# DLRM tower: embedding gather, projections, pairwise Gram features, normalised layers, MLP

A Trainium2 kernel in raw Bass, and a series of changes to it. Each change is traced through the code, then its result is given.

The kernel handles 512 samples in four groups of 128. GpSimd gathers embedding rows, TensorE transposes, projects and multiplies them, ScalarE and VectorE copy PSUM out and normalise, and SyncE loads weights and stacks Gram blocks by DMA. Each engine runs its own program; TensorE, ScalarE and VectorE run theirs over ticks from `START` = -24 up to, but not including, `END` = 150, followed by a tail; a lag decides at which tick a step of a pair, quad, block or group is issued. Buffers such as `T`, `PF`, `gram`, `z`, `zm` and `zx` are reused across groups, most of them as two slots picked by `g % 2`. Only semaphores and each engine's own queue order the accesses.

## The inputs

The reference program's inputs, by name, type and shape:

~~~text
r_dense_t: float32 [512, 256]
ids: int32 [512, 26]
tbl_0: float32 [1250, 64]
tbl_1: float32 [12500, 64]
tbl_2: float32 [12500, 64]
tbl_3: float32 [1250, 64]
tbl_4: float32 [12500, 64]
tbl_5: float32 [1250, 64]
tbl_6: float32 [1250, 64]
tbl_7: float32 [1000, 64]
tbl_8: float32 [1250, 64]
tbl_9: float32 [1250, 64]
tbl_10: float32 [1000, 64]
tbl_11: float32 [1250, 64]
tbl_12: float32 [1250, 64]
tbl_13: float32 [1000, 64]
tbl_14: float32 [1000, 64]
tbl_15: float32 [125000, 64]
tbl_16: float32 [125000, 64]
tbl_17: float32 [1000, 64]
tbl_18: float32 [12500, 64]
tbl_19: float32 [1250, 64]
tbl_20: float32 [1250, 64]
tbl_21: float32 [1000, 64]
tbl_22: float32 [125000, 64]
tbl_23: float32 [12500, 64]
tbl_24: float32 [12500, 64]
tbl_25: float32 [1000, 64]
W_top1: float32 [768, 512]
b_top1: float32 [512]
W_top2: float32 [512, 256]
b_top2: float32 [256]
W_top3: float32 [256, 1]
L0_rec_Wd: float32 [128, 256]
L0_rec_gd: float32 [128]
L0_rec_bd: float32 [128]
L0_rec_Ws: float32 [128, 64]
L0_rec_gs: float32 [128]
L0_rec_bs: float32 [128]
L0_rec_Wsi: float32 [32, 26]
L0_rec_gsi: float32 [32]
L0_rec_bsi: float32 [32]
L0_rec_Wl: float32 [512, 528]
L0_rec_gl: float32 [512]
L0_rec_bl: float32 [512]
~~~

## The kernel

This version passes the check below. Parts that the changes do not touch are left out, as marked.

~~~python
from contextlib import ExitStack
import numpy as np
import concourse.bass as bass
from concourse import mybir
ALU = mybir.AluOpType
ACT = mybir.ActivationFunctionType
AX_X = mybir.AxisListType.X
F32 = mybir.dt.float32
BF16 = mybir.dt.bfloat16
I32 = mybir.dt.int32
P = 128
EPS = 1e-5
B = 512
NF = 26
D = 64
E = 128
PR = 32
DENSE = 256
OUT = 512
KEPT = 384
H1 = 512
H2 = 256
GROUP = 128
NG = B // GROUP
TILES = GROUP * NF // P
PAIRS = TILES // 2
HALF = TILES // 2
QS = 16
QUARTERS = GROUP // QS
BLOCKS = QUARTERS // 2
QUAD = 4 * D
ITEMS = 2 * PR + 3
SLOTS = QS // 4
NB = GROUP // 4
KC = PR // 8
ROW_ONE, ROW_S, ROW_XS = 32, 64, 96
ROWS_X = ROW_XS + 1
def span(k):
    return P * k // NF, (P * k + P - 1) // NF
SPANS = [span(k)[1] - span(k)[0] + 1 for k in range(HALF)]
AT = [sum(SPANS[:k]) for k in range(HALF)]
NSPAN = sum(SPANS)
# ... lines 43 to 50 left out
LAST_PAIR = [(QS * NF * (c + 1) - 1) // P for c in range(BLOCKS)]
FIRST_PAIR = [QS * NF * c // P for c in range(BLOCKS)]
STEPS = NG * PAIRS
QUADS = STEPS // 2
QUADS_AHEAD = 3
TICKS = 4
CHUNKS = [3, 0, 1, 2]
START, END = -24, 150
def pairs_at(tick, lag, n=STEPS):
    k, rest = divmod(tick - lag, TICKS)
    return [k] if rest == 0 and 0 <= k < n else []
def quads_at(tick, lag):
    return [k // 2 for k in pairs_at(tick, lag) if k % 2 == 0]
def blocks_at(tick, lag):
    return [BLOCKS * (k // PAIRS) + c for k in pairs_at(tick, lag) for c in range(BLOCKS) if LAST_PAIR[c] == k % PAIRS]
def groups_at(tick, lag, n=NG):
    return [g for g in range(n) if TICKS * PAIRS * (g + 1) + lag == tick]
def gram_entry(p, k):
    i, c = p % PR, KC * (p // PR) + k
    return None if i == c else (i, c) if i > c else (PR - 1 - i, PR - 1 - c)
STACKING = 16 * 4 * 4
ACT_PARTS = [(1, 1), (1, 2), (1, 3), (3, 2), (3, 3)]
POOL_PARTS = [(2, 0), (2, 1), (2, 2), (2, 3)]
DVE_PARTS = [(a, r) for a in range(4) for r in range(4) if (a, r) not in ACT_PARTS + POOL_PARTS]
EARLY = [slice(0, NB // 2), slice(NB // 2, NB - NB // 4)]
LATE = slice(NB - NB // 4, NB)
LATE_LOADS = 13
NTU, NPC = 2, 2
def wait_if_any(eng, semaphore, value):
    if value > 0:
        eng.wait_ge(semaphore, value)
def dlrm_tower(nc, t):
    ctx = ExitStack()
    with ctx:
        def sb(name, shape, dt=F32):
            return ctx.enter_context(nc.sbuf_tensor(name, shape, dt))
        def pb(name, shape):
            return ctx.enter_context(nc.psum_tensor(name, shape, F32))
        def sem(name):
            return ctx.enter_context(nc.semaphore(name))
# ... lines 91 to 105 left out
        T = sb("T", [P, GROUP // 2, ITEMS])
# ... lines 107 to 161 left out
        gg = sb("gg", [P, 4, KC])
        sel = sb("sel", [P, 2, KC, PR])
        fold = sb("fold", [P, KC, ROWS_X])
        fold_b = sb("fold_b", [P, KC, PR])
        foldx = sb("foldx", [PR, ROWS_X])
        gbsi = sb("gbsi", [PR, 2])
        mask = sb("mask", [P, KC], I32)
        glbl = sb("glbl", [P, 2, KEPT // P])
        w1 = sb("w1", [P, (KEPT + DENSE) // P, H1])
        wl_m = sb("wl_m", [P, KC])
        wlx_m = sb("wlx_m", [PR, 1])
        b1 = sb("b1", [P, H1 // P])
        b1_bl = sb("b1_bl", [P, H1 // P])
        b2_row = sb("b2_row", [1, H2])
        w2 = sb("w2", [P, H1 // P, H2])
        b2 = sb("b2", [P, H2 // P])
        w3 = sb("w3", [P, H2 // P])
        ones = sb("ones", [P, P])
        eps = sb("eps", [P, 1])
        warm = sb("warm", [P, 1])
        TU = [pb(f"tu{i}", [P, 512]) for i in range(NTU)]
        PC = [pb(f"pc{i}", [P, QS, PR]) for i in range(NPC)]
        PY = [pb(f"py{i}", [P, QS, PR]) for i in range(2)]
        PZ = pb("pz", [P, 512])
        PZv = PZ[:, 0:SLOTS * ITEMS].rearrange("p (b c) -> p c b", c=ITEMS)
        PF = pb("pf", [P, 512])
# ... lines 188 to 255 left out
        f_bn_ready = sem("f_bn_ready")
        f_mv_ready = sem("f_mv_ready")
        f_r_ready = sem("f_r_ready")
        znorm_ready = sem("znorm_ready")
        h1_sum_ready = sem("h1_sum_ready")
        stacked = [sem(f"stacked{i}") for i in range(2)]
        early_stacked = sem("early_stacked")
        late_stacked = sem("late_stacked")
        zx_late_ready = sem("zx_late_ready")
        wl_centred = sem("wl_centred")
        bl_done = sem("bl_done")
        b1_ready = sem("b1_ready")
        flat_done = sem("flat_done")
        f_sq_ready = sem("f_sq_ready")
        var_done = sem("var_done")
        sd_ready = sem("sd_ready")
        dense_sd_ready = sem("dense_sd_ready")
        f_raw_ready = sem("f_raw_ready")
        w1_ready = sem("w1_ready")
# ... lines 275 to 279 left out
        def last_flat(o):
            return PY[CHUNKS.index(o) % 2][:, :, :].rearrange("p b c -> p (b c)")[:, 0:P]
        variance = PY[0][:, :, :].rearrange("p b c -> p (b c)")[:, 2 * P:3 * P]
        def folded(g, a, r, columns):
            at = PR * (a % 2) + KC * r
            of = gram[PR * a:PR * a + PR, g % 2, at:at + KC, columns]
            row, k, column = of.ap
            return bass.AP(of.tensor, of.offset, [row, (NB * (PR - KC - 2 * KC * r), 2), k, column])
        def layer1(g, m):
            return PF[:, P * m:P * m + P] if g < NG - 1 else [*TU, *(c[:, :, :].rearrange("p b c -> p (b c)") for c in PC)][m][:, 0:P]
        def layer2(g, m):
            return PF[:, P * m:P * m + P] if g < NG - 1 else [PF, PZ][m][:, 0:P]
        def layer3(g):
            return PF[0:1, 0:GROUP] if g < NG - 1 else TU[0][0:1, 0:GROUP]
        block = ctx.enter_context(nc.Block())
        @block.sync
        def _(sp):
# ... lines 297 to 300 left out
            sp.dma_start(sel9[:, :, :], t["sel9"]).then_inc(l_nine, 16)
            sp.wait_ge(gathered[5], 32)
            for dst, src in ((wl, "wl"), (wlx, "wlx"), (gb, "gb"), (sel, "sel"), (gbsi, "gbsi"), (mask, "mask"),
                             (glbl, "glbl"), (w1, "w1"), (b1, "b1"), (w2, "w2"), (b2, "b2"), (b2_row, "b2_row"), (w3, "w3")):
                sp.dma_start(dst[tuple(slice(None) for _ in dst.shape)], t[src]).then_inc(l_late, 16)
            def stack(g, samples):
                sp.wait_ge(gram_ready, g * QUARTERS + samples.stop // SLOTS)
                wait_if_any(sp, f_done, g - 1)
                for a in range(4):
                    for r in range(4):
                        sp.dma_start(z[g % 2][PR * r:PR * r + PR, :, a, :, samples], folded(g, a, r, samples)).then_inc(stacked[g % 2], 16)
# ... lines 312 to 317 left out
        def _(pool):
            pool.memset(eps[:, :], EPS).then_inc(consts_ready, 1)
            pool.memset(ones[:, :], 1.0).then_inc(consts_ready, 1)
            pool.memset(mbd[:, :], 0.0).then_inc(consts_ready, 1)
            pool.memset(T[:, :, ITEMS - 1:ITEMS], 1.0).then_inc(consts_ready, 1)
            pool.memset(fold[:, :, :], 0.0).then_inc(consts_ready, 1)
            pool.memset(foldx[:, :], 0.0).then_inc(consts_ready, 1)
            for i in range(2):
                pool.memset(zx[i][:, :, :], 0.0).then_inc(consts_ready, 1)
            pool.wait_ge(consts_ready, 8)
            for i in range(2):
                pool.memset(zx[i][ROW_ONE:ROW_ONE + 1, :, :], 1.0).then_inc(consts_ready, 1)
            pool.wait_ge(consts_ready, 10)
            def gather(pairs):
                for pair in pairs:
                    g, j = divmod(pair, PAIRS)
                    if pair % 2 == 0:
                        wait_if_any(pool, t_done, pair // 2 + 1 - QUADS_AHEAD)
                    for half in range(2):
                        pool.indirect_dma_start(
                            emb[:, 2 * pair + half, :], None, t["tables"],
                            bass.IndirectOffsetOnAxis(ap=rows_at[:, 2 * g + half, j:j + 1], axis=0),
                        ).then_inc(gathered[pair], 16)
            pool.wait_ge(rows_ready, 1)
            gather(range(STEPS))
            last = NG - 1
            pool.wait_ge(f_done, last - 1)
            for samples in EARLY:
                pool.wait_ge(gram_ready, last * QUARTERS + samples.stop // SLOTS)
                for a in range(4):
                    for r in range(4):
                        i = pool.tensor_copy(z[last % 2][PR * r:PR * r + PR, :, a, :, samples], folded(last, a, r, samples))
                i.then_inc(early_stacked, 1)
            pool.wait_ge(gram_ready, NG * QUARTERS)
            for a, r in POOL_PARTS:
                i = pool.tensor_copy(z[last % 2][PR * r:PR * r + PR, :, a, :, LATE], folded(last, a, r, LATE))
            i.then_inc(late_stacked, 1)
# ... lines 355 to 360 left out
        def _(pe):
            def transposes(i):
                for half in range(2):
                    pe.wait_ge(gathered[2 * i + half], 32)
                    if half == 0:
                        wait_if_any(pe, multiplied, i + 1 - NTU)
# ... lines 367 to 414 left out
            def gram_products(m, half):
                pe.wait_ge(T_ready, 2 * m + half + 1)
                if m % BLOCKS == 0 and half == 0:
                    pe.wait_ge(xcol_ready, m // BLOCKS + 1)
                wait_if_any(pe, gram_ready, 2 * m + half)
                at = QS // 2 * (2 * (m % BLOCKS) + half)
                for b in range(SLOTS):
# ... lines 422 to 425 left out
                mm.then_inc(z_done, 1)
            def flat_layer(g, k):
                if k == 0:
                    pe.wait_ge(merged, g + 1)
                    pe.wait_ge(zx_xs_ready, g + 1)
                    wait_if_any(pe, y_ready, g)
                    if g == 0:
                        pe.wait_ge(d1_ready, H1 // P)
                        pe.wait_ge(wl5_ready, 1)
                        pe.wait_ge(wl_ready, KC)
                if k < KC:
                    pe.matmul(PF[:, :], zm[g % 2][:, k, :, :].rearrange("p a b -> p (a b)"), wl[:, k, :],
                              start=(k == 0), stop=False)
                else:
                    pe.wait_ge(linear_ready, g + 1)
                    pe.matmul(PF[:, :], zx[g % 2][0:ROWS_X, :, :].rearrange("p a b -> p (a b)"), wl5[0:ROWS_X, :],
                              start=False, stop=True).then_inc(f_done, 1)
            def z_transposes(g):
                pe.wait_ge(znorm_ready, g + 1)
                for c in range(KEPT // P):
                    mm = pe.transpose(PF[:, P * c:P * c + P], znorm[:, P * c:P * c + P], ident)
                mm.then_inc(tz_done, 1)
            def last_flat_layer(n):
                o = CHUNKS[n]
                if n == 0:
                    pe.wait_ge(merged, NG + 1)
                wait_if_any(pe, f_raw_ready, n - 1)
                for k in range(KC):
                    pe.matmul(last_flat(o), wl[:, k, P * o:P * o + P], zm[(NG - 1) % 2][:, k, :, :].rearrange("p a b -> p (a b)"),
                              start=(k == 0), stop=False)
                if n == 0:
                    pe.wait_ge(zx_xs_ready, NG)
                    pe.wait_ge(zx_late_ready, 2)
                pe.matmul(last_flat(o), wl5[0:ROWS_X, P * o:P * o + P], zx[(NG - 1) % 2][0:ROWS_X, :, :].rearrange("p a b -> p (a b)"),
                          start=False, stop=True).then_inc(flat_done, 1)
            def square_sums(n):
                o = CHUNKS[n]
                pe.wait_ge(f_sq_ready, n + 1)
                pe.wait_ge(f_raw_ready, OUT // P - 1)
                mm = pe.matmul(variance, ones[:, :], f_sq[:, o, :], start=(n == 0), stop=(n == OUT // P - 1), skip_group_check=True)
                if n == OUT // P - 1:
                    mm.then_inc(var_done, 1)
            def bias_rows():
                pe.wait_ge(l_late, 16 * LATE_LOADS)
                pe.wait_ge(wl5_ready, 1)
                for m in range(H1 // P):
                    for c in range(KEPT // P):
                        mm = pe.matmul(PF[:, m:m + 1], w1[:, c, P * m:P * m + P], glbl[:, 1, c:c + 1],
                                       start=(c == 0), stop=(c == KEPT // P - 1))
                mm.then_inc(bl_done, 1)
# ... lines 476 to 483 left out
            def mlp1(g, m):
                pe.wait_ge(zT_ready, g + 1)
                if g == 0 and m == 0:
                    pe.wait_ge(w1_ready, KEPT // P)
                for c in range(3):
                    mm = pe.matmul(layer1(g, m), w1[:, c, P * m:P * m + P], zT[:, c, :], start=(c == 0), stop=(c == 2))
                if m == H1 // P - 1:
                    mm.then_inc(m1_done, 1)
            def last_mlp1(c):
                pe.wait_ge(f_raw_ready, CHUNKS.index(c) + 1)
                for m in range(H1 // P):
                    pe.matmul(layer1(NG - 1, m), w1[:, c, P * m:P * m + P], f_raw[:, c, :], start=(c == 0), stop=False)
            def last_dense(m):
                pe.wait_ge(dense_sd_ready, m // 2 + 1)
                pe.matmul(layer1(NG - 1, m), ident, dense_sd[:, m, :], start=False, stop=True).then_inc(m1_done, 1)
            def last_bias2():
                pe.wait_ge(sd_ready, 1)
                pe.wait_ge(y_ready, NG - 1)
                for m in range(H2 // P):
                    pe.matmul(layer2(NG - 1, m), b2_row[0:1, P * m:P * m + P], sd[0:1, :], start=True, stop=False)
# ... lines 504 to 517 left out
            def mlp3(g):
                pe.wait_ge(h2_ready, g + 1)
                for c in range(H2 // P):
                    mm = pe.matmul(layer3(g), w3[:, c:c + 1], h2[:, c, :],
                                   start=(c == 0), stop=(c == H2 // P - 1))
                mm.then_inc(m3_done, 1)
            def bias_sums():
                pe.wait_ge(consts_ready, 2)
                pe.wait_ge(wsi_ready, 1)
                pe.matmul(PZ[:, 0:PR], ones[0:NF, :], wsi_rows[0:NF, 0, :], start=True, stop=True).then_inc(sc_done, 1)
            def spread_matrix():
                pe.wait_ge(l_proj, 16)
                pe.wait_ge(wsT_ready, 1)
                pe.transpose(TU[1][:, 0:P], wsT, ident).then_inc(wc_done, 1)
                pe.wait_ge(wc_ready, 1)
                pe.matmul(TU[1][:, P:2 * P], wc[:, :], wc[:, :], start=True, stop=True).then_inc(m_done, 1)
# ... lines 534 to 541 left out
            def x_transposes():
                pe.wait_ge(x_rows_ready, 1)
                for g in range(NG):
                    mm = pe.transpose(PF[:, GROUP * g:GROUP * (g + 1)], x_rows[:, g, :], ident)
                mm.then_inc(xt_done, 1)
            def x_sums():
                pe.wait_ge(xT_ready, 1)
                pe.matmul(PF[0:1, :], ones[:, 0:1], xT[:, :], start=True, stop=True).then_inc(xs_done, 1)
            def folded_weights():
                pe.wait_ge(fold_ready, 1)
                pe.wait_ge(wl_centred, 2)
                pe.wait_ge(xs_ready, 1)
                for k in range(KC):
                    pe.matmul(PF[0:ROWS_X, :], fold[:, k, :], wl[:, k, :], start=(k == 0), stop=False)
                pe.matmul(PF[0:ROWS_X, :], foldx[:, :], wlx[:, :], start=False, stop=True).then_inc(w5_done, 1)
            for tick in range(START, END):
                for g in groups_at(tick, 41, NG - 2):
                    flat_layer(g, 1)
                for g in groups_at(tick, 88, NG - 2):
                    mlp3(g)
# ... lines 562 to 586 left out
                    x_sums()
                if tick == -22:
                    spread_matrix()
                for m in blocks_at(tick, 12):
                    gram_products(m, 0)
                for g in groups_at(tick, 45, NG - 2):
                    flat_layer(g, 2)
                for g in groups_at(tick, 63, NG - 2):
                    mlp1(g, 0)
                if tick == 26:
                    folded_weights()
                if tick == 35:
                    bias_rows()
                for g in groups_at(tick, 69, NG - 2):
                    mlp1(g, 3)
                for g in groups_at(tick, 40, NG - 2):
                    flat_layer(g, 0)
                for i in quads_at(tick, -20):
                    transposes(i)
# ... lines 606 to 691 left out
        def _(act):
# ... lines 693 to 704 left out
            def embT_copy(i):
                act.wait_ge(t_done, i + 1)
                act.activation(embT[:, i % 2, :], TU[i % NTU][:, 0:QUAD], ACT.Copy).then_inc(embT_ready, 1)
            def u_spread(i):
                act.wait_ge(u_ms_ready, i + 1)
                act.activation(u_sd[:, i % 2, :], u_ms[:, i % 2, :], ACT.Sqrt).then_inc(u_sd_ready, 1)
            def c_copy(m):
                act.wait_ge(c_done, m + 1)
                wait_if_any(act, y_done, m - 1)
                act.activation(cs[:, m % 2, :, :], PC[m % NPC][:, :, :], ACT.Copy).then_inc(cs_ready, 1)
            def y_square(m):
                act.wait_ge(y_done, m + 1)
                for half in range(2):
                    act.activation(ysq[:, half, :, :], PY[half][:, :, :], ACT.Square,
                                   scale=float(PR) ** -0.5).then_inc(ysq_ready, 1)
            def y_spread(m):
                act.wait_ge(y_ms_ready, 2 * m + 2)
                act.activation(y_sd[:, m % 2, :, :], y_ms[:, m % 2, :, :], ACT.Sqrt, bias=eps[:, :]).then_inc(y_sd_ready, 1)
            def gram_copy(m, half):
                g, q = m // BLOCKS, 2 * (m % BLOCKS) + half
                act.wait_ge(z_done, 2 * m + half + 1)
                wait_if_any(act, stacked[g % 2], STACKING * (g // 2))
                act.activation(gram[:, g % 2, :, SLOTS * q:SLOTS * (q + 1)], PZv,
                               ACT.Copy).then_inc(gram_ready, 1)
            def x_columns(g):
                wait_if_any(act, z_done, g * QUARTERS)
                act.activation(T[:, :, 2 * PR:2 * PR + 2].rearrange("p (b h) s -> p b h s", h=2),
                               xT[:, GROUP * g:GROUP * (g + 1)].rearrange("p (h s b) -> p b h s", h=2, s=2), ACT.Copy).then_inc(xcol_ready, 1)
            def x_sums_copy(g):
                act.wait_ge(consts_ready, 10)
                act.wait_ge(xs_ready, 1)
                wait_if_any(act, f_done, g - 1)
                act.activation(zx[g % 2][ROW_XS:ROW_XS + 1, :, :].rearrange("p a b -> p (a b)"),
                               xs[ROW_XS:ROW_XS + 1, g, :, :].rearrange("p a b -> p (a b)"),
                               ACT.Copy).then_inc(zx_xs_ready, 1)
            def f_spread(g):
                act.wait_ge(f_mv_ready, g + 1)
                act.activation(f_sd[:, :], f_mv[:, 1:2], ACT.Sqrt, bias=eps[:, :]).then_inc(f_sd_ready, 1)
            def z_scaled(g):
                act.wait_ge(l_late, 16 * LATE_LOADS)
                act.wait_ge(tz_done, g + 1)
                for c in range(KEPT // P):
                    a = act.activation(zT[:, c, :], PF[:, P * c:P * c + P], ACT.Copy)
                a.then_inc(zT_ready, 1)
            def scale_w1(c):
                act.wait_ge(bl_done, 1)
                act.activation(w1[:, c, :], w1[:, c, :], ACT.Copy, scale=glbl[:, 0, c:c + 1]).then_inc(w1_ready, 1)
            def last_squares(n):
                act.wait_ge(f_raw_ready, n + 1)
                act.activation(f_sq[:, CHUNKS[n], :], f_raw[:, CHUNKS[n], :], ACT.Square, scale=float(OUT) ** -0.5).then_inc(f_sq_ready, 1)
            def last_sd():
                act.wait_ge(var_done, 1)
                act.activation(sd[:, :], variance, ACT.Sqrt, bias=eps[:, :]).then_inc(sd_ready, 1)
            def late_linear(g):
                for a in range(2):
                    of = gram[PR * a:PR * a + PR, g % 2, :, :]
                    act.activation(zx[g % 2][0:PR, a, :], of[:, 2 * PR + a % 2, :], ACT.Copy)
                    i = act.activation(zx[g % 2][ROW_S:ROW_S + PR, a, :], of[:, ITEMS - 1, :], ACT.Copy)
                i.then_inc(zx_late_ready, 1)
            def dense_copy(m):
                if m == 0:
                    act.wait_ge(b1_ready, 1)
                act.wait_ge(d1_done, m + 1)
                act.activation(dense1[:, m, :], PF[:, :], ACT.Identity, bias=b1_bl[:, m:m + 1]).then_inc(d1_ready, 1)
            def h1_relu(g):
                if g < NG - 1:
                    act.wait_ge(h1_sum_ready, g + 1)
                    act.activation(h1[:, :, :], h1[:, :, :], ACT.Relu).then_inc(h1_ready, 1)
                else:
                    for m in range(H1 // P):
                        act.wait_ge(m1_done, g + m + 1)
                        act.activation(h1[:, m, :], layer1(g, m), ACT.Relu).then_inc(h1_ready, 1)
            def scale_wl(k):
                act.wait_ge(w5_done, 1)
                act.wait_ge(fold_ready, 1)
                act.activation(wl[:, k, :], wl[:, k, :], ACT.Copy, scale=gg[:, 0, k:k + 1]).then_inc(wl_ready, 1)
            def h2_relu(g):
                act.wait_ge(m2_done, g + 1)
                for m in range(H2 // P):
                    if g < NG - 1:
                        a = act.activation(h2[:, m, :], layer2(g, m), ACT.Relu, bias=b2[:, m:m + 1])
                    else:
                        a = act.activation(h2[:, m, :], layer2(g, m), ACT.Relu)
                a.then_inc(h2_ready, 1)
            def y_copy(g):
                act.wait_ge(m3_done, g + 1)
                act.activation(y_row[0:1, GROUP * g:GROUP * (g + 1)], layer3(g),
                               ACT.Copy).then_inc(y_ready, 1)
            def xs_copy():
                act.wait_ge(xs_done, 1)
                act.activation(xs[ROW_XS:ROW_XS + 1, :, :, :].rearrange("p g a b -> p (g a b)"), PF[0:1, :],
                               ACT.Copy).then_inc(xs_ready, 1)
            def wl5_copy():
                act.wait_ge(w5_done, 1)
                act.activation(wl5[0:ROWS_X, :], PF[0:ROWS_X, :], ACT.Copy).then_inc(wl5_ready, 1)
            def late_stack(g, samples):
                act.wait_ge(gram_ready, QUARTERS * (g + 1))
                for a, r in ACT_PARTS:
                    i = act.activation(z[g % 2][PR * r:PR * r + PR, :, a, :, samples], folded(g, a, r, samples), ACT.Copy)
                i.then_inc(late_stacked, 1)
            def x_spread():
                act.wait_ge(x_done, 1)
                for g in range(NG):
                    a = act.activation(xsq[:, g, :], PF[:, E * g:E * g + E], ACT.Square, scale=float(E) ** -0.5,
                                       accum_out=x_ms[:, g:g + 1])
                a.then_inc(x_ms_ready, 1)
                act.wait_ge(x_ms_ready, 1)
                act.activation(x_sd[:, :], x_ms[:, :], ACT.Sqrt, bias=eps[:, :]).then_inc(x_sd_ready, 1)
            def x_scaled():
                act.wait_ge(l_comb, 16)
                act.wait_ge(xt_done, 1)
                act.activation(xT[:, :], PF[:, :], ACT.Identity, scale=gdbd[:, 0:1],
                               bias=gdbd[:, 1:2]).then_inc(xT_ready, 1)
            for tick in range(START, END):
                for k in pairs_at(tick, 32, KC):
                    scale_wl(k)
                for g in groups_at(tick, -38, NG - 1):
                    x_sums_copy(g)
                if tick == 1:
                    x_scaled()
                if tick == 30:
                    wl5_copy()
                if tick == 41:
                    for c in range(KEPT // P):
                        scale_w1(c)
                for m in pairs_at(tick, 44, H1 // P):
                    dense_copy(m)
                for m in blocks_at(tick, 17):
                    gram_copy(m, 1)
                for g in groups_at(tick, 75, NG - 2):
# ... lines 835 to 921 left out
        def _(dve):
            steps = [0]
            def chain(ins):
                steps[0] += 1
                ins.then_inc(dve_setup, 1)
                dve.wait_ge(dve_setup, steps[0])
# ... lines 928 to 948 left out
            def x_normalised():
                dve.wait_ge(x_sd_ready, 1)
                dve.reciprocal(x_r[:, :], x_sd[:, :]).then_inc(x_r_ready, 1)
                dve.wait_ge(x_r_ready, 1)
                dve.tensor_tensor(x_rows[:, :, :], PF[:, :].rearrange("p (g e) -> p g e", e=E),
                                  x_r[:, :].unsqueeze(2).to_broadcast([P, NG, E]), ALU.mult).then_inc(x_rows_ready, 1)
            def fold_weights():
                dve.wait_ge(l_late, 16 * LATE_LOADS)
                dve.wait_ge(consts_ready, 10)
                ga, gB, ba, bB = (gb[:, i, :] for i in range(4))
                chain(dve.tensor_tensor(gg[:, 0, :], ga, gB, ALU.mult))
                chain(dve.tensor_tensor(gg[:, 1, :], ga, bB, ALU.mult))
                chain(dve.tensor_tensor(gg[:, 2, :], gB, ba, ALU.mult))
                chain(dve.tensor_tensor(gg[:, 3, :], ba, bB, ALU.mult))
                chain(dve.tensor_tensor(fold_b[:, :, :], sel[:, 1, :, :],
                                        gg[:, 2, :].unsqueeze(2).to_broadcast([P, KC, PR]), ALU.mult))
                to = fold[:, :, ROW_S:ROW_S + PR]
                chain(dve.tensor_tensor(to, sel[:, 0, :, :], gg[:, 1, :].unsqueeze(2).to_broadcast([P, KC, PR]), ALU.mult))
                chain(dve.tensor_tensor(to, to, fold_b[:, :, :], ALU.add))
                chain(dve.tensor_scalar(fold[:, :, ROW_ONE:ROW_ONE + 1], gg[:, 3, :].unsqueeze(2), float(E), None,
                                        ALU.mult))
                chain(dve.tensor_scalar(foldx[:, 0:PR], ident[0:PR, 0:PR], gbsi[:, 0:1], None, ALU.mult))
                dve.tensor_copy(foldx[:, ROW_XS:ROW_XS + 1], gbsi[:, 1:2]).then_inc(fold_ready, 1)
            def first_layer_sums(g):
                dve.wait_ge(m1_done, g + 1)
                dve.wait_ge(d1_ready, H1 // P)
                wait_if_any(dve, m2_done, g)
                dve.tensor_tensor(h1[:, :, :], PF[:, :].rearrange("p (m b) -> p m b", b=GROUP),
                                  dense1[:, :, GROUP * g:GROUP * (g + 1)], ALU.add).then_inc(h1_sum_ready, 1)
            def centre_ws():
                dve.wait_ge(l_proj, 16)
                chain(dve.tensor_reduce(ws_m[:, :], wsT, AX_X, ALU.add))
                chain(dve.tensor_scalar(ws_m[:, :], ws_m[:, :], -1.0 / E, None, ALU.mult))
                dve.tensor_tensor(wsT, wsT, ws_m[:, :].to_broadcast([P, E]), ALU.add).then_inc(wsT_ready, 1)
            def centre_wsi():
                dve.wait_ge(l_comb, 16)
                chain(dve.tensor_reduce(wsi_m[:, :], wsi_rows, AX_X, ALU.add))
                chain(dve.tensor_scalar(wsi_m[:, :], wsi_m[:, :], -1.0 / PR, None, ALU.mult))
                dve.tensor_tensor(wsi_rows, wsi_rows, wsi_m[:, :].unsqueeze(2).to_broadcast([P, HALF, PR]),
                                  ALU.add).then_inc(wsi_ready, 1)
            def centre_wd():
                dve.wait_ge(l_dense, 32)
                chain(dve.tensor_reduce(wd_m[:, :], wdT[:, :, :], AX_X, ALU.add))
                chain(dve.tensor_scalar(wd_m[:, :], wd_m[:, :], -1.0 / E, None, ALU.mult))
                dve.tensor_tensor(wdT[:, :, :], wdT[:, :, :], wd_m[:, :].unsqueeze(2).to_broadcast([P, DENSE // P, E]),
                                  ALU.add).then_inc(wd_ready, 1)
            def gamma_weights():
                dve.wait_ge(wsT_ready, 1)
                dve.wait_ge(l_comb, 16)
                dve.tensor_tensor(wg[:, :], wsT, gs_b, ALU.mult).then_inc(wg_ready, 1)
            def u_sums(i):
                dve.wait_ge(v_done, i + 1)
                dve.tensor_tensor(prod[:, i % 2, :], TU[i % NTU][:, QUAD:2 * QUAD],
                                  emb[:, 4 * i:4 * i + 4, :].rearrange("p t d -> p (t d)"), ALU.mult).then_inc(multiplied, 1)
                dve.wait_ge(multiplied, i + 1)
                dve.tensor_reduce(u_sum[:, i % 2, :], prod[:, i % 2, :].rearrange("p (t d) -> p t d", d=D), AX_X,
                                  ALU.add).then_inc(u_sum_ready, 1)
                dve.wait_ge(u_sum_ready, i + 1)
                dve.tensor_scalar(u_ms[:, i % 2, :], u_sum[:, i % 2, :], 0.0, EPS, ALU.max, ALU.add).then_inc(u_ms_ready, 1)
            def scale_rows(i):
                dve.wait_ge(u_sd_ready, i + 1)
                dve.reciprocal(u_r[:, i % 2, :], u_sd[:, i % 2, :]).then_inc(u_r_ready, 1)
                dve.wait_ge(u_r_ready, i + 1)
                rows = emb[:, 4 * i:4 * i + 4, :]
                dve.tensor_tensor(rows, rows, u_r[:, i % 2, :].unsqueeze(2).to_broadcast([P, 4, D]),
                                  ALU.mult).then_inc(scaled, 1)
            def y_sums(m):
                for half in range(2):
                    dve.wait_ge(ysq_ready, 2 * m + half + 1)
                    dve.tensor_reduce(y_ms[:, m % 2, half, :], ysq[:, half, :, :], AX_X, ALU.add).then_inc(y_ms_ready, 1)
            def normalise(m):
                dve.wait_ge(y_sd_ready, m + 1)
                dve.reciprocal(y_r[:, m % 2, :, :], y_sd[:, m % 2, :, :]).then_inc(y_r_ready, 1)
                dve.wait_ge(y_r_ready, m + 1)
                at = QS * (m % BLOCKS)
                for half in range(2):
                    to = T[:, at + QS // 2 * half:at + QS // 2 * (half + 1), 0:2 * PR].rearrange("p b (s c) -> p b s c", s=2)
                    dve.tensor_tensor(to, PY[half][:, :, :].rearrange("p (b s) c -> p b s c", s=2),
                                      y_r[:, m % 2, half, :].rearrange("p (b s) -> p b s", s=2).unsqueeze(3)
                                      .to_broadcast([P, QS // 2, 2, PR]), ALU.mult).then_inc(T_ready, 1)
            def turn_and_choose(g, samples, n):
                dve.stream_shuffle(zm[g % 2][:, ::-1, :, samples].rearrange("p k a b -> p a k b"), z[g % 2][:, 1, :, :, samples],
                                   [PR - 1 - i for i in range(PR)]).then_inc(turned, 1)
                dve.wait_ge(turned, n)
                dve.copy_predicated(zm[g % 2][:, :, :, samples],
                                    mask[:, :].unsqueeze(2).unsqueeze(3).to_broadcast([P, KC, 4, samples.stop - samples.start]),
                                    z[g % 2][:, 0, :, :, samples].rearrange("p a k b -> p k a b")).then_inc(merged, 1)
            def merge(g):
                dve.wait_ge(stacked[g % 2], STACKING * (g // 2 + 1))
                turn_and_choose(g, slice(0, NB), g + 1)
            def early_merge():
                dve.wait_ge(early_stacked, 2)
                turn_and_choose(NG - 1, slice(0, LATE.start), NG)
            def late_merge():
                dve.wait_ge(late_stacked, 3)
                turn_and_choose(NG - 1, LATE, NG + 1)
            def centre_wl():
                dve.wait_ge(l_late, 16 * LATE_LOADS)
                chain(dve.tensor_reduce(wl_m[:, :], wl[:, :, :], AX_X, ALU.add))
                chain(dve.tensor_scalar(wl_m[:, :], wl_m[:, :], -1.0 / OUT, None, ALU.mult))
                dve.tensor_tensor(wl[:, :, :], wl[:, :, :], wl_m[:, :].unsqueeze(2).to_broadcast([P, KC, OUT]),
                                  ALU.add).then_inc(wl_centred, 1)
            def centre_wlx():
                chain(dve.tensor_reduce(wlx_m[:, :], wlx[:, :], AX_X, ALU.add))
                chain(dve.tensor_scalar(wlx_m[:, :], wlx_m[:, :], -1.0 / OUT, None, ALU.mult))
                dve.tensor_tensor(wlx[:, :], wlx[:, :], wlx_m[:, :].to_broadcast([PR, OUT]), ALU.add).then_inc(wl_centred, 1)
            def bias_of_bl():
                dve.wait_ge(bl_done, 1)
                dve.tensor_tensor(b1_bl[:, :], PF[:, 0:H1 // P], b1[:, :], ALU.add).then_inc(b1_ready, 1)
            def last_chunk(n):
                dve.wait_ge(flat_done, n + 1)
                dve.tensor_copy(f_raw[:, CHUNKS[n], :], last_flat(CHUNKS[n])).then_inc(f_raw_ready, 1)
            def scaled_dense(half):
                if half == 0:
                    dve.wait_ge(sd_ready, 1)
                ms = slice(2 * half, 2 * half + 2)
                dve.tensor_tensor(dense_sd[:, ms, :], dense1[:, ms, GROUP * (NG - 1):],
                                  sd[:, :].unsqueeze(1).to_broadcast([P, 2, GROUP]), ALU.mult).then_inc(dense_sd_ready, 1)
            def last_reciprocal():
                dve.reciprocal(r_row[:, :], sd[0:1, :]).then_inc(r_row_ready, 1)
            def last_y():
                dve.wait_ge(m3_done, NG)
                dve.wait_ge(r_row_ready, 1)
                dve.tensor_tensor(y_row[0:1, GROUP * (NG - 1):], layer3(NG - 1), r_row[:, :], ALU.mult).then_inc(y_ready, 1)
            def late_stack(g, samples):
                dve.wait_ge(gram_ready, QUARTERS * (g + 1))
                for a, r in DVE_PARTS:
                    i = dve.tensor_copy(z[g % 2][PR * r:PR * r + PR, :, a, :, samples], folded(g, a, r, samples))
                i.then_inc(late_stacked, 1)
            def z_stats(g):
                dve.wait_ge(f_done, g + 1)
                dve.bn_stats(f_bn[:, :], PF[:, :]).then_inc(f_bn_ready, 1)
                dve.wait_ge(f_bn_ready, g + 1)
                dve.bn_aggr(f_mv[:, :], f_bn[:, :]).then_inc(f_mv_ready, 1)
            def z_normalised(g):
                dve.wait_ge(f_sd_ready, g + 1)
                dve.reciprocal(f_r[:, :], f_sd[:, :]).then_inc(f_r_ready, 1)
                dve.wait_ge(f_r_ready, g + 1)
                dve.tensor_scalar(znorm[:, :], PF[:, 0:KEPT], f_mv[:, 0:1], f_r[:, :],
                                  ALU.subtract, ALU.mult).then_inc(znorm_ready, 1)
            def linear_features(g, a):
                if a == 0:
                    dve.wait_ge(gram_ready, (g + 1) * QUARTERS)
                    wait_if_any(dve, f_done, g - 1)
                of = gram[PR * a:PR * a + PR, g % 2, :, :]
                dve.tensor_copy(zx[g % 2][0:PR, a, :], of[:, 2 * PR + a % 2, :])
                i = dve.tensor_copy(zx[g % 2][ROW_S:ROW_S + PR, a, :], of[:, ITEMS - 1, :])
                if a == 3:
                    i.then_inc(linear_ready, 1)
            dve.wait_ge(l_ids, 16)
            dve.tensor_tensor(rows_at[:, :, :], ids.rearrange("p (h k) -> p h k", k=HALF),
                              bases.unsqueeze(1).to_broadcast([P, NG * TILES // HALF, HALF]),
                              ALU.add).then_inc(rows_ready, 1)
            for tick in range(START, END):
                for i in quads_at(tick, -15):
# ... lines 1104 to 1107 left out
                    y_sums(m)
                for k in pairs_at(tick, -18, HALF):
                    place(k)
                for g in groups_at(tick, 68, NG - 2):
                    first_layer_sums(g)
                if tick == -10:
                    x_normalised()
                if tick == -23:
                    centre_ws()
                for g in groups_at(tick, 6, NG - 1):
                    linear_features(g, 0)
                for g in groups_at(tick, 44, NG - 2):
                    z_stats(g)
                if tick == -18:
                    centre_wd()
                for g in groups_at(tick, 32, NG - 1):
                    merge(g)
                if tick == 6:
                    fold_weights()
                if tick == 10:
                    centre_wl()
                if tick == 18:
                    centre_wlx()
                if tick == 38:
                    bias_of_bl()
                for g in groups_at(tick, 7, NG - 1):
                    linear_features(g, 1)
                for g in groups_at(tick, 44, NG - 2):
                    z_normalised(g)
                for g in groups_at(tick, 9, NG - 1):
                    linear_features(g, 2)
                if tick == -19:
                    centre_wsi()
                for g in groups_at(tick, 10, NG - 1):
                    linear_features(g, 3)
                if tick == -3:
                    gamma_weights()
                for i in quads_at(tick, -12):
                    scale_rows(i)
                for m in blocks_at(tick, 2):
                    normalise(m)
            last = NG - 1
            end = BLOCKS * NG - 1
            u_sums(QUADS - 5)
            y_sums(end - 4)
            normalise(end - 4)
            scale_rows(QUADS - 5)
            first_layer_sums(1)
            u_sums(QUADS - 4)
            u_sums(QUADS - 3)
            linear_features(last - 1, 0)
            scale_rows(QUADS - 4)
            scale_rows(QUADS - 3)
            y_sums(end - 3)
            linear_features(last - 1, 1)
            normalise(end - 3)
            u_sums(QUADS - 2)
            scale_rows(QUADS - 2)
            y_sums(end - 2)
            normalise(end - 2)
            merge(last - 1)
            linear_features(last - 1, 2)
            u_sums(QUADS - 1)
            scale_rows(QUADS - 1)
            y_sums(end - 1)
            linear_features(last - 1, 3)
            normalise(end - 1)
            z_stats(last - 1)
            z_normalised(last - 1)
            y_sums(end)
            normalise(end)
            early_merge()
            late_stack(last, LATE)
            late_merge()
            first_layer_sums(2)
# ... lines 1183 to 1190 left out
def layouts(inputs):
# ... lines 1192 to 1208 left out
    out["comb_w"] = np.concatenate([wsi_rows.reshape(P, HALF * PR), in_span, np.tile(a["L0_rec_gs"], (P, 1)),
# ... lines 1210 to 1243 left out
def kernel(**inputs):
# ... lines 1245 to 1248 left out
    t = {k[:-5]: nc.dram_tensor(k, v.shape, mybir.dt.from_np(v.dtype), kind="ExternalInput").ap()
         for k, v in arrays.items()}
    t["out"] = nc.dram_tensor("y_dram", (B, 1), F32, kind="ExternalOutput").ap()
# ... lines 1252 to 1255 left out
~~~

## The check

Each version is built for the chip and then run in the instruction-level simulator with its race detector on. The run must end, and the outputs must be finite and agree with the reference within bounds. A version can fail by a data race (a PSUM bank conflict among them), a semaphore race, a deadlock, NaN or inf, wrong values, a read of memory that it has not written, or a refusal by the build. The simulator fills memory that was never written with NaN and refuses most reads of bytes that still belong to an earlier tile.

## Change 1, to the kernel above

~~~diff
--- before.py
+++ after.py
@@ -168,8 +168,8 @@
         mask = sb("mask", [P, KC], I32)
         glbl = sb("glbl", [P, 2, KEPT // P])
         w1 = sb("w1", [P, (KEPT + DENSE) // P, H1])
-        wl_m = sb("wl_m", [P, KC])
-        wlx_m = sb("wlx_m", [PR, 1])
+        wl_sum = sb("wl_sum", [P, KC + 1])
+        wl_m = sb("wl_m", [P, KC + 1])
         b1 = sb("b1", [P, H1 // P])
         b1_bl = sb("b1_bl", [P, H1 // P])
         b2_row = sb("b2_row", [1, H2])
@@ -262,7 +262,8 @@
         early_stacked = sem("early_stacked")
         late_stacked = sem("late_stacked")
         zx_late_ready = sem("zx_late_ready")
-        wl_centred = sem("wl_centred")
+        wl_summed = sem("wl_summed")
+        wl_m_ready = sem("wl_m_ready")
         bl_done = sem("bl_done")
         b1_ready = sem("b1_ready")
         flat_done = sem("flat_done")
@@ -432,7 +433,7 @@
                     if g == 0:
                         pe.wait_ge(d1_ready, H1 // P)
                         pe.wait_ge(wl5_ready, 1)
-                        pe.wait_ge(wl_ready, KC)
+                        pe.wait_ge(wl_ready, KC + 1)
                 if k < KC:
                     pe.matmul(PF[:, :], zm[g % 2][:, k, :, :].rearrange("p a b -> p (a b)"), wl[:, k, :],
                               start=(k == 0), stop=False)
@@ -549,7 +550,6 @@
                 pe.matmul(PF[0:1, :], ones[:, 0:1], xT[:, :], start=True, stop=True).then_inc(xs_done, 1)
             def folded_weights():
                 pe.wait_ge(fold_ready, 1)
-                pe.wait_ge(wl_centred, 2)
                 pe.wait_ge(xs_ready, 1)
                 for k in range(KC):
                     pe.matmul(PF[0:ROWS_X, :], fold[:, k, :], wl[:, k, :], start=(k == 0), stop=False)
@@ -593,7 +593,7 @@
                     flat_layer(g, 2)
                 for g in groups_at(tick, 63, NG - 2):
                     mlp1(g, 0)
-                if tick == 26:
+                if tick == 20:
                     folded_weights()
                 if tick == 35:
                     bias_rows()
@@ -777,7 +777,10 @@
             def scale_wl(k):
                 act.wait_ge(w5_done, 1)
                 act.wait_ge(fold_ready, 1)
-                act.activation(wl[:, k, :], wl[:, k, :], ACT.Copy, scale=gg[:, 0, k:k + 1]).then_inc(wl_ready, 1)
+                act.activation(wl[:, k, :], wl[:, k, :], ACT.Copy, scale=gg[:, 0, k:k + 1], accum_out=wl_sum[:, k:k + 1]).then_inc(wl_summed, 1)
+            def centre_wl(k):
+                act.wait_ge(wl_m_ready, 1)
+                act.activation(wl[:, k, :], wl[:, k, :], ACT.Identity, bias=wl_m[:, k:k + 1]).then_inc(wl_ready, 1)
             def h2_relu(g):
                 act.wait_ge(m2_done, g + 1)
                 for m in range(H2 // P):
@@ -796,7 +799,10 @@
                                ACT.Copy).then_inc(xs_ready, 1)
             def wl5_copy():
                 act.wait_ge(w5_done, 1)
-                act.activation(wl5[0:ROWS_X, :], PF[0:ROWS_X, :], ACT.Copy).then_inc(wl5_ready, 1)
+                act.activation(wl5[0:ROWS_X, :], PF[0:ROWS_X, :], ACT.Copy, accum_out=wl_sum[0:ROWS_X, KC:]).then_inc(wl5_ready, 1)
+            def centre_wl5():
+                act.wait_ge(wl_m_ready, 2)
+                act.activation(wl5[0:ROWS_X, :], wl5[0:ROWS_X, :], ACT.Identity, bias=wl_m[0:ROWS_X, KC:]).then_inc(wl_ready, 1)
             def late_stack(g, samples):
                 act.wait_ge(gram_ready, QUARTERS * (g + 1))
                 for a, r in ACT_PARTS:
@@ -816,8 +822,12 @@
                 act.activation(xT[:, :], PF[:, :], ACT.Identity, scale=gdbd[:, 0:1],
                                bias=gdbd[:, 1:2]).then_inc(xT_ready, 1)
             for tick in range(START, END):
-                for k in pairs_at(tick, 32, KC):
+                for k in pairs_at(tick, 28, KC):
                     scale_wl(k)
+                for k in pairs_at(tick, 46, KC):
+                    centre_wl(k)
+                if tick == 52:
+                    centre_wl5()
                 for g in groups_at(tick, -38, NG - 1):
                     x_sums_copy(g)
                 if tick == 1:
@@ -1042,16 +1052,13 @@
             def late_merge():
                 dve.wait_ge(late_stacked, 3)
                 turn_and_choose(NG - 1, LATE, NG + 1)
-            def centre_wl():
-                dve.wait_ge(l_late, 16 * LATE_LOADS)
-                chain(dve.tensor_reduce(wl_m[:, :], wl[:, :, :], AX_X, ALU.add))
-                chain(dve.tensor_scalar(wl_m[:, :], wl_m[:, :], -1.0 / OUT, None, ALU.mult))
-                dve.tensor_tensor(wl[:, :, :], wl[:, :, :], wl_m[:, :].unsqueeze(2).to_broadcast([P, KC, OUT]),
-                                  ALU.add).then_inc(wl_centred, 1)
-            def centre_wlx():
-                chain(dve.tensor_reduce(wlx_m[:, :], wlx[:, :], AX_X, ALU.add))
-                chain(dve.tensor_scalar(wlx_m[:, :], wlx_m[:, :], -1.0 / OUT, None, ALU.mult))
-                dve.tensor_tensor(wlx[:, :], wlx[:, :], wlx_m[:, :].to_broadcast([PR, OUT]), ALU.add).then_inc(wl_centred, 1)
+            def wl_means(n):
+                if n == 0:
+                    dve.wait_ge(wl_summed, KC)
+                    dve.tensor_scalar(wl_m[:, 0:KC], wl_sum[:, 0:KC], -1.0 / OUT, None, ALU.mult).then_inc(wl_m_ready, 1)
+                else:
+                    dve.wait_ge(wl5_ready, 1)
+                    dve.tensor_scalar(wl_m[0:ROWS_X, KC:], wl_sum[0:ROWS_X, KC:], -1.0 / OUT, None, ALU.mult).then_inc(wl_m_ready, 1)
             def bias_of_bl():
                 dve.wait_ge(bl_done, 1)
                 dve.tensor_tensor(b1_bl[:, :], PF[:, 0:H1 // P], b1[:, :], ALU.add).then_inc(b1_ready, 1)
@@ -1124,10 +1131,10 @@
                     merge(g)
                 if tick == 6:
                     fold_weights()
-                if tick == 10:
-                    centre_wl()
-                if tick == 18:
-                    centre_wlx()
+                if tick == 40:
+                    wl_means(0)
+                if tick == 48:
+                    wl_means(1)
                 if tick == 38:
                     bias_of_bl()
                 for g in groups_at(tick, 7, NG - 1):
~~~

The change moves the centring of `wl` from VectorE before `folded_weights` to ScalarE after scaling, centres `wl5` separately, and takes the row sums from `accum_out`. Two things are to be checked: whether `wl_summed`, `wl5_ready`, `wl_m_ready` and `wl_ready` order every access to `wl`, `wl5`, `wl_sum` and `wl_m`, and whether centring after folding and scaling yields the same `wl` and `wl5`.

`folded_weights` reads `wl` behind `fold_ready`, which VectorE posts after `l_late` has reached 16 * 13 = 208. `scale_wl(k)` rewrites `wl` after `w5_done`, carried by the last of five products; the Trainium skill's page "TensorE: Matmul & The Clock Gate" has matmuls complete in program order, so all five have read. Four `scale_wl` calls raise `wl_summed` to 4, `wl_means(0)` waits for that and posts `wl_m_ready` 1, and `centre_wl` waits for 1. `wl5_copy` posts `wl5_ready`, `wl_means(1)` waits for it and posts 2, and `centre_wl5` waits for 2. Four `centre_wl` calls and `centre_wl5` make `wl_ready` 5, the `KC + 1` that `flat_layer` asks for. Every access is ordered. The move of `folded_weights` to tick 20 adds no wait: `fold_ready` is posted at VectorE tick 6, and `x_sums_copy(0)` already waits for `xs_ready` at ScalarE tick 52 - 38 = 14.

Scaling a row of `wl` by `gg[:, 0, k]` scales its mean too, so adding the scaled sum times -1/512 leaves the factor times the centred row. A row of `wl5` is a linear sum of rows of `wl` and `wlx`, and its mean is the same sum of their means. Both arrays keep their values up to rounding.

Verdict: it passes the check.

Result: the version passed the check.

## Change 2, on top of change 1

~~~diff
--- before.py
+++ after.py
@@ -262,6 +262,7 @@
         early_stacked = sem("early_stacked")
         late_stacked = sem("late_stacked")
         zx_late_ready = sem("zx_late_ready")
+        zx_pool_ready = sem("zx_pool_ready")
         wl_summed = sem("wl_summed")
         wl_m_ready = sem("wl_m_ready")
         bl_done = sem("bl_done")
@@ -343,6 +344,14 @@
             gather(range(STEPS))
             last = NG - 1
             pool.wait_ge(f_done, last - 1)
+            pool.wait_ge(gram_ready, last * QUARTERS)
+            for pair in range(STEPS - 6, STEPS):
+                pool.wait_ge(gathered[pair], 32)
+            for a in range(4):
+                of = gram[PR * a:PR * a + PR, (last - 1) % 2, :, :]
+                pool.tensor_copy(zx[(last - 1) % 2][0:PR, a, :], of[:, 2 * PR + a % 2, :])
+                i = pool.tensor_copy(zx[(last - 1) % 2][ROW_S:ROW_S + PR, a, :], of[:, ITEMS - 1, :])
+            i.then_inc(zx_pool_ready, 1)
             for samples in EARLY:
                 pool.wait_ge(gram_ready, last * QUARTERS + samples.stop // SLOTS)
                 for a in range(4):
@@ -438,7 +447,10 @@
                     pe.matmul(PF[:, :], zm[g % 2][:, k, :, :].rearrange("p a b -> p (a b)"), wl[:, k, :],
                               start=(k == 0), stop=False)
                 else:
-                    pe.wait_ge(linear_ready, g + 1)
+                    if g < NG - 2:
+                        pe.wait_ge(linear_ready, g + 1)
+                    else:
+                        pe.wait_ge(zx_pool_ready, 1)
                     pe.matmul(PF[:, :], zx[g % 2][0:ROWS_X, :, :].rearrange("p a b -> p (a b)"), wl5[0:ROWS_X, :],
                               start=False, stop=True).then_inc(f_done, 1)
             def z_transposes(g):
@@ -832,7 +844,7 @@
                     x_sums_copy(g)
                 if tick == 1:
                     x_scaled()
-                if tick == 30:
+                if tick == 23:
                     wl5_copy()
                 if tick == 41:
                     for c in range(KEPT // P):
@@ -1121,7 +1133,7 @@
                     x_normalised()
                 if tick == -23:
                     centre_ws()
-                for g in groups_at(tick, 6, NG - 1):
+                for g in groups_at(tick, 6, NG - 2):
                     linear_features(g, 0)
                 for g in groups_at(tick, 44, NG - 2):
                     z_stats(g)
@@ -1137,15 +1149,15 @@
                     wl_means(1)
                 if tick == 38:
                     bias_of_bl()
-                for g in groups_at(tick, 7, NG - 1):
+                for g in groups_at(tick, 7, NG - 2):
                     linear_features(g, 1)
                 for g in groups_at(tick, 44, NG - 2):
                     z_normalised(g)
-                for g in groups_at(tick, 9, NG - 1):
+                for g in groups_at(tick, 9, NG - 2):
                     linear_features(g, 2)
                 if tick == -19:
                     centre_wsi()
-                for g in groups_at(tick, 10, NG - 1):
+                for g in groups_at(tick, 10, NG - 2):
                     linear_features(g, 3)
                 if tick == -3:
                     gamma_weights()
@@ -1162,7 +1174,6 @@
             first_layer_sums(1)
             u_sums(QUADS - 4)
             u_sums(QUADS - 3)
-            linear_features(last - 1, 0)
             scale_rows(QUADS - 4)
             scale_rows(QUADS - 3)
             y_sums(end - 3)
~~~

The change adds GpSimd copies of group `last - 1`'s linear features under `zx_pool_ready`, removes VectorE's `linear_features(last - 1, 0)`, narrows the loop ranges, and moves `wl5_copy` to tick 23. Two things are to be checked: whether VectorE's remaining `linear_features(last - 1, ...)` writes to `zx` are ordered against GpSimd's writes and TensorE's read, and whether those calls still follow the needed `gram_ready` and `f_done` counts.

GpSimd copies all four slices of group 2 into `zx[0]` and posts `zx_pool_ready`, which only `flat_layer` waits for. VectorE's tail still calls `linear_features(last - 1, 1)`, then 2 and 3, writing the same rows. GpSimd's `gram_ready` 24 takes no data from VectorE past `normalise(end - 4)`, and VectorE's printed wait on GpSimd's memory work ahead of these calls is `consts_ready` 10, for the memsets. So the two writes of `zx[0][0:PR, 1, :]` have no order, and the race stands at that copy. Slice 3 adds a second fault: its call follows `merge(last - 1)` and `scale_rows(QUADS - 1)`, so `merged` 3 and `scaled` 26 can release TensorE and its `zx` read is unordered against it. Slice 1 comes earlier in VectorE's program and is met first.

The `gram_ready` and `f_done` waits sat under `if a == 0`. `z_stats(1)` at tick 148 waits for `f_done` 2, and `merge(last - 1)` implies `gram_ready` 24 for slices 2 and 3; slice 1 keeps no `gram_ready` wait of its own. Taken from finished `gram` columns both copies hold equal bytes, yet the detector refuses unordered writes.

Verdict: it fails with a data race.

Result: the version failed with a data race.

~~~text
RaceCondition: Single-core race (core 0)
WRITE(zx0) without proper synchronization with prior op WRITE(zx0) which is Pool instruction #121, but this WRITE is only synchronized with Pool instructions through #14.
Prior Instruction I-486 :  PL TensorCopy out=[dt.float32@zx0_set+32:[[128, 32], [1, 32]]] in=[dt.float32@gram_set+139296:[[4288, 32], [1, 32]]] 
Current Instruction I-2533 : DVE TensorCopy out=[dt.float32@zx0_set+32:[[128, 32], [1, 32]]] in=[dt.float32@gram_set+139296:[[4288, 32], [1, 32]]] 
~~~

## Change 3, on top of change 1

~~~diff
--- before.py
+++ after.py
@@ -433,7 +433,7 @@
                     if g == 0:
                         pe.wait_ge(d1_ready, H1 // P)
                         pe.wait_ge(wl5_ready, 1)
-                        pe.wait_ge(wl_ready, KC + 1)
+                        pe.wait_ge(wl_ready, KC)
                 if k < KC:
                     pe.matmul(PF[:, :], zm[g % 2][:, k, :, :].rearrange("p a b -> p (a b)"), wl[:, k, :],
                               start=(k == 0), stop=False)
@@ -832,7 +832,7 @@
                     x_sums_copy(g)
                 if tick == 1:
                     x_scaled()
-                if tick == 30:
+                if tick == 23:
                     wl5_copy()
                 if tick == 41:
                     for c in range(KEPT // P):
~~~

The change lowers `flat_layer`'s first wait on `wl_ready` from `KC + 1` to `KC` and moves `wl5_copy` from tick 30 to tick 23. Two things are to be checked: whether all `centre_wl` and `centre_wl5` writes are ordered before TensorE reads `wl` and `wl5`, and whether TensorE can reach `folded_weights` at tick 20 without a ScalarE signal issued after `wl5_copy`.

`wl_ready` is raised by `centre_wl(0)` at ScalarE tick 46, `centre_wl(1)` at 50, `centre_wl5` at 52, `centre_wl(2)` at 54 and `centre_wl(3)` at 58. A wait for 4 covers `wl5` and slices 0 to 2, but not slice 3. The same `flat_layer` call waits for `merged` 1, from `merge(0)` at VectorE tick 84. Ahead of it, at tick 58, `linear_features(0, 0)` waits for `gram_ready` 8. The eighth increment is `gram_copy(3, 1)` at ScalarE tick 17 + 48 = 65, behind `centre_wl(3)` on a queue that the Trainium skill's page "PSUM — Partial Sum Buffer" calls strict FIFO. All five writes precede TensorE's reads.

`folded_weights` stands at TensorE tick 20, three ticks ahead of `wl5_copy`. It waits for `fold_ready`, posted at VectorE tick 6, and for `xs_ready`. ScalarE itself waits for `xs_ready` in `x_sums_copy(0)` at tick 52 - 38 = 14, so that signal is issued before tick 23. Both signals are older than `wl5_copy`, and `w5_done` reaches it. `bias_rows` waits for `wl5_ready` before it rewrites `PF`.

Verdict: it passes the check.

Result: the version passed the check.

## Change 4, on top of change 1

~~~diff
--- before.py
+++ after.py
@@ -262,6 +262,7 @@
         early_stacked = sem("early_stacked")
         late_stacked = sem("late_stacked")
         zx_late_ready = sem("zx_late_ready")
+        zx_pool_ready = sem("zx_pool_ready")
         wl_summed = sem("wl_summed")
         wl_m_ready = sem("wl_m_ready")
         bl_done = sem("bl_done")
@@ -343,6 +344,14 @@
             gather(range(STEPS))
             last = NG - 1
             pool.wait_ge(f_done, last - 1)
+            pool.wait_ge(gram_ready, last * QUARTERS)
+            for pair in range(STEPS - 6, STEPS):
+                pool.wait_ge(gathered[pair], 32)
+            for a in range(4):
+                of = gram[PR * a:PR * a + PR, (last - 1) % 2, :, :]
+                pool.tensor_copy(zx[(last - 1) % 2][0:PR, a, :], of[:, 2 * PR + a % 2, :])
+                i = pool.tensor_copy(zx[(last - 1) % 2][ROW_S:ROW_S + PR, a, :], of[:, ITEMS - 1, :])
+            i.then_inc(zx_pool_ready, 1)
             for samples in EARLY:
                 pool.wait_ge(gram_ready, last * QUARTERS + samples.stop // SLOTS)
                 for a in range(4):
@@ -438,7 +447,10 @@
                     pe.matmul(PF[:, :], zm[g % 2][:, k, :, :].rearrange("p a b -> p (a b)"), wl[:, k, :],
                               start=(k == 0), stop=False)
                 else:
-                    pe.wait_ge(linear_ready, g + 1)
+                    if g < NG - 2:
+                        pe.wait_ge(linear_ready, g + 1)
+                    else:
+                        pe.wait_ge(zx_pool_ready, 1)
                     pe.matmul(PF[:, :], zx[g % 2][0:ROWS_X, :, :].rearrange("p a b -> p (a b)"), wl5[0:ROWS_X, :],
                               start=False, stop=True).then_inc(f_done, 1)
             def z_transposes(g):
@@ -832,7 +844,7 @@
                     x_sums_copy(g)
                 if tick == 1:
                     x_scaled()
-                if tick == 30:
+                if tick == 23:
                     wl5_copy()
                 if tick == 41:
                     for c in range(KEPT // P):
@@ -1121,7 +1133,7 @@
                     x_normalised()
                 if tick == -23:
                     centre_ws()
-                for g in groups_at(tick, 6, NG - 1):
+                for g in groups_at(tick, 6, NG - 2):
                     linear_features(g, 0)
                 for g in groups_at(tick, 44, NG - 2):
                     z_stats(g)
@@ -1137,15 +1149,15 @@
                     wl_means(1)
                 if tick == 38:
                     bias_of_bl()
-                for g in groups_at(tick, 7, NG - 1):
+                for g in groups_at(tick, 7, NG - 2):
                     linear_features(g, 1)
                 for g in groups_at(tick, 44, NG - 2):
                     z_normalised(g)
-                for g in groups_at(tick, 9, NG - 1):
+                for g in groups_at(tick, 9, NG - 2):
                     linear_features(g, 2)
                 if tick == -19:
                     centre_wsi()
-                for g in groups_at(tick, 10, NG - 1):
+                for g in groups_at(tick, 10, NG - 2):
                     linear_features(g, 3)
                 if tick == -3:
                     gamma_weights()
@@ -1162,22 +1174,18 @@
             first_layer_sums(1)
             u_sums(QUADS - 4)
             u_sums(QUADS - 3)
-            linear_features(last - 1, 0)
             scale_rows(QUADS - 4)
             scale_rows(QUADS - 3)
             y_sums(end - 3)
-            linear_features(last - 1, 1)
             normalise(end - 3)
             u_sums(QUADS - 2)
             scale_rows(QUADS - 2)
             y_sums(end - 2)
             normalise(end - 2)
             merge(last - 1)
-            linear_features(last - 1, 2)
             u_sums(QUADS - 1)
             scale_rows(QUADS - 1)
             y_sums(end - 1)
-            linear_features(last - 1, 3)
             normalise(end - 1)
             z_stats(last - 1)
             z_normalised(last - 1)
~~~

The change gives group `last - 1`'s linear features to GpSimd, after waits on `gram_ready` and the last six `gathered` semaphores, drops VectorE's calls, and moves `wl5_copy` to tick 23. Two things are to be checked: whether `normalise` overwrites `T` only after `gram_products` reads it, without `linear_features(last - 1, 0)`, and whether GpSimd's waits can all be met while TensorE waits on `zx_pool_ready`.

`normalise(12)` to `normalise(15)` rewrite the blocks of `T` that `gram_products` read for blocks 8 to 11. At VectorE tick 148 `z_stats(1)` waits for `f_done` 2; TensorE opens that group at tick 144, behind `gram_products(9, 0)` at 140, whose `gram_ready` 18 means block 8 has been read. `gram_copy(9, 1)`, which waits for `z_done` 20, is at ScalarE tick 145. Block 13 ends at pair 45, 180 ticks on, and its `y_spread` waits for `y_sums(end - 2)`, printed after VectorE's loop. `merge(last - 1)` precedes the last two and waits for `stacked[0]` 512, which rests on `gram_ready` 24. All four overwrites come late enough.

GpSimd waits for `f_done` 2, `gram_ready` 24 and `gathered` 46 to 51. Groups 0 and 1 reach `f_done` through `linear_ready`. TensorE's `flat_layer(2, 0)` waits for `merged` 3, which already implies `gram_ready` 24, before it waits on `zx_pool_ready`. Every gather is issued by then, two of 16 increments per pair, making 32. The earlier `t_done` 23 covers pairs up to 45, which `normalise(end - 2)`, ahead of `merge(last - 1)`, needs too. No wait leads back to TensorE's.

Verdict: it passes the check.

Result: the version passed the check.

## Change 5, on top of change 4

~~~diff
--- before.py
+++ after.py
@@ -1157,7 +1157,7 @@
                     linear_features(g, 2)
                 if tick == -19:
                     centre_wsi()
-                for g in groups_at(tick, 10, NG - 2):
+                for g in groups_at(tick, 10, NG - 1):
                     linear_features(g, 3)
                 if tick == -3:
                     gamma_weights()
@@ -1174,6 +1174,7 @@
             first_layer_sums(1)
             u_sums(QUADS - 4)
             u_sums(QUADS - 3)
+            linear_features(last - 1, 0)
             scale_rows(QUADS - 4)
             scale_rows(QUADS - 3)
             y_sums(end - 3)
~~~

The change restores VectorE's tail call `linear_features(last - 1, 0)` beside GpSimd's copies and widens the loop range for `linear_features(g, 3)` to `NG - 1`. Two things are to be checked: whether VectorE's write of slice `a = 0` in `zx[(last - 1) % 2]` is ordered against GpSimd's write and TensorE's read, and whether the wider range adds no conflicting `linear_features` call before `END`.

`linear_features(last - 1, 0)` waits for `gram_ready` 24 and `f_done` 1, then writes `zx[0][0:PR, 0, :]` and rows 64-95 of that slice. GpSimd writes the same rows after `f_done` 2, `gram_ready` 24 and `gathered` 46 to 51. GpSimd's `gram_ready` 24 takes no data from VectorE past `normalise(end - 4)`, ahead of the call in the tail. The call does not wait for `zx_pool_ready`; only TensorE does. TensorE's read is ordered against both, by `zx_pool_ready` 1 and by `merged` 3, since `merge(last - 1)` follows the call on VectorE. The two writes of slice 0 have no order between them, and the first copy into `zx[0][0:PR, 0, :]` is a race.

The wider range belongs to `linear_features(g, 3)`. Group 2 would come at 52 * 3 + 10 = 166, beyond `END` = 150, so the loop still issues it only at ticks 62 and 114, and no further call is added. Both engines copy the same finished `gram` columns, so the two writes carry equal bytes; the detector's rule on unordered writes is what breaks.

Verdict: it fails with a data race.

Result: the version failed with a data race.

~~~text
RaceCondition: Single-core race (core 0)
WRITE(zx0) without proper synchronization with prior op WRITE(zx0) which is Pool instruction #119, but this WRITE is only synchronized with Pool instructions through #14.
Prior Instruction I-484 :  PL TensorCopy wait:S[gathered51]>=32 out=[dt.float32@zx0_set:[[128, 32], [1, 32]]] in=[dt.float32@gram_set+2048:[[4288, 32], [1, 32]]] 
Current Instruction I-2523 : DVE TensorCopy wait:S[f_done]>=1 out=[dt.float32@zx0_set:[[128, 32], [1, 32]]] in=[dt.float32@gram_set+2048:[[4288, 32], [1, 32]]] 
~~~
